# Adaptive-norm block: expert-routed linear attention and mixture-of-experts feed-forward

A Trainium2 kernel in raw Bass, and a series of changes to it. Each change is traced through the code, then its result is given.

The first block normalises and modulates `x`, routes the rows, puts them and their queries into `hq`, and lets the sync engine clear the DRAM buffer `hs` with `zero_rows`. In the second block gpsimd scatters each batch's rows into `hs` by `idxs`. Sync then loads one expert group at a time into a ring of four, and the tensor, scalar and vector engines compute chunked causal attention with the zero-padded buffers `vx` and `qx`. Results are stored over the first half of the `hs` rows, gathered back, weighed, normalised and added to `x_all`, and later blocks finish the feed-forward's routing and run its experts. Each engine has its own stream, batches run through `rounds` with a lag of up to three, and counted semaphores such as `s_scat`, `s_z`, `s_vz` and `s_os` order the engines and the DMAs.

## The inputs

The reference program's inputs, by name, type and shape:

~~~text
L0_attn_x: float32 [16, 512, 128]
L0_attn_gate_w: float32 [8, 128]
L0_attn_q_w: float32 [128, 128]
L0_attn_k_w: float32 [8, 128, 128]
L0_attn_v_w: float32 [8, 128, 128]
L0_attn_fmq1_w: float32 [16, 16]
L0_attn_fmq2_w: float32 [16, 16]
L0_attn_fmk1_w: float32 [16, 16]
L0_attn_fmk2_w: float32 [16, 16]
L0_attn_norm_w: float32 [16]
L0_attn_o_w: float32 [128, 128]
L0_ffn_lin0_w: float32 [128, 128]
L0_ffn_lin0_b: float32 [128]
L0_ffn_swi1_w1: float32 [128, 128]
L0_ffn_swi1_b1: float32 [128]
L0_ffn_swi1_w2: float32 [128, 128]
L0_ffn_swi1_b2: float32 [128]
L0_ffn_gate_w: float32 [8, 128]
L0_ffn_exp_w1: float32 [8, 128, 128]
L0_ffn_exp_w3: float32 [8, 128, 128]
L0_ffn_exp_w2: float32 [8, 128, 128]
L0_ffn_sh_w1: float32 [128, 256]
L0_ffn_sh_w3: float32 [128, 256]
L0_ffn_sh_w2: float32 [256, 128]
L0_ffn_lin1_w: float32 [128, 128]
L0_ffn_lin1_b: float32 [128]
L0_ffn_swi2_w1: float32 [128, 128]
L0_ffn_swi2_b1: float32 [128]
L0_ffn_swi2_w2: float32 [128, 128]
L0_ffn_swi2_b2: float32 [128]
L0_c: float32 [16, 128]
L0_wmod: float32 [128, 768]
~~~

## The kernel

This version passes the check below. Parts that the changes do not touch are left out, as marked.

~~~python
from contextlib import ExitStack
import concourse.bass as bass
from concourse import mybir
ALU = mybir.AluOpType
ACT = mybir.ActivationFunctionType
AX = mybir.AxisListType
F32 = mybir.dt.float32
F32R = mybir.dt.float32r
BF16 = mybir.dt.bfloat16
U32 = mybir.dt.uint32
I32 = mybir.dt.int32
P = 128
D = 128
NB = 16
S = 512
NT = S // P
TILES = NB * NT
E = 8
TOPA = 2
TOPF = 4
CAP = 256
H = 8
DK = 16
C = 64
NCH = CAP // C
ROW = 2 * D
G = NB * E
SH = 2
EPS = 1e-5
FAR = 1.0e6
LOW = -1.0e30
ZW = 1024
def bcast(ap, shape):
    return ap.to_broadcast(shape) if hasattr(ap, "to_broadcast") else ap.broadcast_to(shape)
def past(eng, semaphore, value):
    if not isinstance(value, int) or value > 0:
        eng.wait_ge(semaphore, value)
def adaln_block(nc, x, gate_wT, q_w, k_w, v_wT, fmT, norm_c, o_wT, lin0, lin0_b, s1w1, s1b1, s1w2, s1b2, fgateT,
                ew1, ew3, ew2, shw1, shw3, shw2, lin1, lin1_b, s2w1, s2b1, s2w2, s2b2, cT, wmod, out):
    ctx = ExitStack()
    with ctx:
        def sb(name, shape, dt=F32):
            return ctx.enter_context(nc.sbuf_tensor(name, shape, dt))
        def sem(name):
            return ctx.enter_context(nc.semaphore(name))
        hs = nc.dram_tensor("routed_rows", [G * CAP, ROW], F32, kind="Internal").ap()
        halves = hs.rearrange("r (k d) -> (r k) d", k=2)
        bank = [ctx.enter_context(nc.psum_tensor(f"bank{i}", [P, 512], F32)) for i in range(8)]
        x_all = sb("x_all", [P, TILES, D])
        hq = sb("hq", [P, TILES, ROW])
        ident = sb("ident", [P, P])
        identb = sb("identb", [P, P], BF16)
        headm = sb("headm", [P, P])
        parity = sb("parity", [P, 2])
        causal = sb("causal", [P, C])
        tri = sb("tri", [P, P], BF16)
        ones = sb("ones", [P, P], BF16)
        sel24 = sb("sel24", [3 * E, E, P], BF16)
        eslot = sb("eslot", [P, E])
        erow = sb("erow", [P, NB, E])
        mods = sb("mods", [P, 6, NB])
        gF = sb("gF", [P, E])
        mat = sb("mat", [P, 6, P])
        bias = sb("bias", [P, 6])
        w1s = sb("w1s", [P, E + SH, P])
        w3s = sb("w3s", [P, E + SH, P])
        w2s = sb("w2s", [P, E + SH, P])
        stats = sb("stats", [P, TILES, 6])
        mean = sb("mean", [P, TILES])
        rstd = sb("rstd", [P, TILES])
        lg = sb("lg", [P, TILES, E])
        wslot = sb("wslot", [P, TILES, TOPA])
        idxs = sb("idxs", [P, TILES, TOPA], U32)
        idxg = sb("idxg", [P, TILES, TOPA], U32)
        w24 = sb("w24", [P, TILES, 3 * E], BF16)
        pa = ExitStack()
        def pb(name, shape, dt=F32):
            return pa.enter_context(nc.sbuf_tensor(name, shape, dt))
        k1T = pb("k1T", [P, E, P])
        k2T = pb("k2T", [P, E, P])
        q1T = pb("q1T", [P, P])
        q2T = pb("q2T", [P, P])
        vT = pb("vT", [P, E, P])
        oT = pb("oT", [P, P])
        gA = pb("gA", [P, E])
        zero = pb("zero", [P, 1, ZW])
        ph = ExitStack()
        kw_raw = ph.enter_context(nc.sbuf_tensor("kw_raw", [P, E, P], F32))
        q_raw = ph.enter_context(nc.sbuf_tensor("q_raw", [P, P], F32))
        fm = ph.enter_context(nc.sbuf_tensor("fm", [P, 4, P], F32))
        cT_s = ph.enter_context(nc.sbuf_tensor("cT_s", [P, NB], F32))
        wmod_s = ph.enter_context(nc.sbuf_tensor("wmod_s", [P, 6 * P], F32))
        normc = ph.enter_context(nc.sbuf_tensor("normc", [P, 1], F32))
        sgn = ph.enter_context(nc.sbuf_tensor("sgn", [P, NB], F32))
        xh = ph.enter_context(nc.sbuf_tensor("xh", [P, 2, NT, D], F32))
        hT = ph.enter_context(nc.sbuf_tensor("hT", [P, 2, S], F32))
        q1s = ph.enter_context(nc.sbuf_tensor("q1s", [P, 2, S], F32))
        qT = ph.enter_context(nc.sbuf_tensor("qT", [P, 2, S], F32))
        tw = [ph.enter_context(nc.sbuf_tensor(f"tw{i}", [P, TILES, E], F32)) for i in range(4)]
        ta = [ph.enter_context(nc.sbuf_tensor(f"ta{i}", [P, TILES], F32)) for i in range(3)]
        selp = ph.enter_context(nc.sbuf_tensor("selp", [P, TILES, E], F32))
        selb = ph.enter_context(nc.sbuf_tensor("selb", [P, TILES, E], BF16))
        MASKS = 18
        NW0, NW1 = 7, 1 + 6 + 6 + 8
        EARLY = 2
# ... lines 106 to 109 left out
        s_zero = sem("zero_made")
        s_z = [sem("first_rows_zeroed"), sem("other_rows_zeroed")]
        s_silu = sem("c_silu")
        s_mod = sem("mod_product")
# ... lines 114 to 142 left out
        def norm_stats(dve, link, var, t):
            link(dve.tensor_tensor(mean[:, :], stats[:, :, 1], stats[:, :, 4], ALU.add))
            link(dve.tensor_scalar(mean[:, :], mean[:, :], 0.5, None, ALU.mult))
            link(dve.tensor_tensor(t, stats[:, :, 1], stats[:, :, 4], ALU.subtract))
            link(dve.tensor_tensor(t, t, t, ALU.mult))
# ... lines 148 to 157 left out
        with nc.Block() as block:
            @block.sync
            def _(sp):
                xv = x.rearrange("b (i p) d -> p (b i) d", p=P)
                q = TILES // 4
                for n in range(4):
                    sp.dma_start(x_all[:, n * q:(n + 1) * q, :], xv[:, n * q:(n + 1) * q, :]).then_inc(s_x[n], 16)
                    if n == 0:
                        for dst, src in ((cT_s[:, :], cT), (wmod_s[:, :], wmod), (q_raw[:, :], q_w),
                                         (fm[:, :, :], fmT.rearrange("f k c -> k f c")), (gA[:, :], gate_wT),
                                         (normc[:, :], norm_c), (kw_raw[:, :, :], k_w.rearrange("e k c -> k e c"))):
                            sp.dma_start(dst, src).then_inc(s_w0, 16)
                zr = CAP * E * ROW // (P * ZW)
                def zero_rows(b):
                    sp.dma_start(hs[b * CAP * E:(b + 1) * CAP * E, :].rearrange("(p r) w -> p (r w)", p=P)
                                 .rearrange("p (r w) -> p r w", w=ZW),
                                 zero[:, :, :].to_broadcast([P, zr, ZW])).then_inc(s_z[b >= EARLY], 16)
                sp.wait_ge(s_zero, 1)
                for b in range(EARLY):
                    zero_rows(b)
                for n, src in enumerate((lin0, s1w1, s1w2, lin1, s2w1, s2w2)):
                    sp.dma_start(mat[:, n, :], src).then_inc(s_w1, 16)
                for n, src in enumerate((lin0_b, s1b1, s1b2, lin1_b, s2b1, s2b2)):
                    sp.dma_start(bias[:, n:n + 1], src).then_inc(s_w1, 16)
                for dst, src in ((oT[:, :], o_wT), (gF[:, :], fgateT), (vT[:, :, :], v_wT.rearrange("e c k -> c e k")),
                                 (w1s[:, 0:E, :], ew1.rearrange("e d h -> d e h")),
                                 (w3s[:, 0:E, :], ew3.rearrange("e d h -> d e h")),
                                 (w2s[:, 0:E, :], ew2.rearrange("e h d -> h e d")),
                                 (w1s[:, E:E + SH, :], shw1.rearrange("d (s h) -> d s h", s=SH)),
                                 (w3s[:, E:E + SH, :], shw3.rearrange("d (s h) -> d s h", s=SH)),
                                 (w2s[:, E:E + SH, :], shw2.rearrange("(s h) d -> h s d", s=SH))):
                    sp.dma_start(dst, src).then_inc(s_w1, 16)
                for b in range(EARLY, NB):
                    zero_rows(b)
# ... lines 192 to 236 left out
            def _(act):
                act.wait_ge(s_w0, 16 * NW0)
                act.activation(cT_s[:, :], cT_s[:, :], ACT.Silu).then_inc(s_silu, 1)
                act.wait_ge(s_fold, 1)
                act.activation(q1T[:, :], bank[6][:, 0:P], ACT.Copy).then_inc(s_wcopy, 1)
                act.activation(q2T[:, :], bank[6][:, P:2 * P], ACT.Copy).then_inc(s_wcopy, 1)
                for e in range(E):
                    act.wait_ge(s_fold, 2 + e)
                    act.activation(k1T[:, e, :], bank[e % 4][:, 0:P], ACT.Copy)
                    act.activation(k2T[:, e, :], bank[e % 4][:, P:2 * P], ACT.Copy).then_inc(s_wcopy, 1)
                act.wait_ge(s_var, 1)
                act.activation(ta[1][:, :], ta[0][:, :], ACT.Sqrt).then_inc(s_sq, 1)
                act.wait_ge(s_mods, 1)
                def step(i, u, at):
                    if at < NB:
                        act.wait_ge(s_xT, i + 1)
                        act.activation(hT[:, u, :], bank[0][:, :], ACT.Identity, bias=mods[:, 0, bass.ds(i, 1)],
                                       scale=mods[:, 1, bass.ds(i, 1)]).then_inc(s_hT, 1)
                    if at:
                        act.wait_ge(s_hb, i)
                        act.activation(hq[:, bass.ds((i - 1) * NT, NT), 0:D],
                                       bank[6][:, :].rearrange("p (i d) -> p i d", d=D), ACT.Copy).then_inc(s_hqh, 1)
                    if at < NB:
                        act.wait_ge(s_qp, i + 1)
                        past(act, s_qf, i - 1)
                        act.activation(q1s[:, u, :], bank[2 + 2 * u][:, :], ACT.Copy).then_inc(s_q1, 1)
                    if at:
                        act.wait_ge(s_qb, i)
                        act.activation(hq[:, bass.ds((i - 1) * NT, NT), D:ROW],
                                       bank[7][:, :].rearrange("p (i d) -> p i d", d=D), ACT.Copy).then_inc(s_hqq, 1)
                steps(act, step)
                act.wait_ge(s_e0, 1)
                act.activation(tw[2][:, :, :], tw[2][:, :, :], ACT.Exp).then_inc(s_e1, 1)
            @block.tensor
            def _(pe):
# ... lines 272 to 281 left out
                for e in range(E):
                    if e >= 4:
                        pe.wait_ge(s_wcopy, 2 + e - 3)
                    pe.matmul(bank[e % 4][:, 0:2 * P], kw_raw[:, e, :], fm[:, 2:4, :].rearrange("p f c -> p (f c)"),
                              start=True, stop=True).then_inc(s_fold, 1)
                pe.wait_ge(s_wcopy, 2 + E)
                pe.wait_ge(s_mask, MASKS)
                pe.wait_ge(s_mods, 1)
                def step(i, u, at):
                    if at < NB:
                        pe.wait_ge(s_xh, i + 1)
                        past(pe, s_hT, i)
                        for k in range(NT):
                            mm = pe.transpose(bank[0][:, k * P:(k + 1) * P], xh[:, u, k, :], ident[:, :])
                        mm.then_inc(s_xT, 1)
                    if at:
                        past(pe, s_lg, i - 1)
                        for k in range(NT):
                            mm = pe.matmul(bank[1][:, k * E:(k + 1) * E], hT[:, 1 - u, k * P:(k + 1) * P], gA[:, :],
                                           start=True, stop=True)
                        mm.then_inc(s_lgp, 1)
                        past(pe, s_hqh, i - 1)
                        for k in range(NT):
                            mm = pe.transpose(bank[6][:, k * P:(k + 1) * P], hT[:, 1 - u, k * P:(k + 1) * P],
                                              ident[:, :])
                        mm.then_inc(s_hb, 1)
                    if at < NB:
                        pe.wait_ge(s_hT, i + 1)
                        past(pe, s_qf, i - 1)
                        pe.matmul(bank[2 + 2 * u][:, :], q1T[:, :], hT[:, u, :], start=True, stop=True)
                        pe.matmul(bank[3 + 2 * u][:, :], q2T[:, :], hT[:, u, :], start=True,
                                  stop=True).then_inc(s_qp, 1)
                    if at:
                        pe.wait_ge(s_qf, i)
                        past(pe, s_hqq, i - 1)
                        for k in range(NT):
                            mm = pe.transpose(bank[7][:, k * P:(k + 1) * P], qT[:, 1 - u, k * P:(k + 1) * P],
                                              ident[:, :])
                        mm.then_inc(s_qb, 1)
# ... lines 321 to 324 left out
                pe.matmul(bank[0][:, :], tri[:, :], flat, start=True, stop=True)
                pe.matmul(bank[1][:, :], ones[:, :], flat, start=True, stop=True).then_inc(s_cnt, 1)
            @block.vector
            def _(dve):
# ... lines 329 to 372 left out
                def step(i, u, at):
                    if at < NB - 1:
                        normalise(i + 1, 1 - u)
                    if at:
                        dve.wait_ge(s_lgp, i)
                        dve.tensor_copy(lg[:, bass.ds((i - 1) * NT, NT), :],
                                        bank[1][:, 0:NT * E].rearrange("p (i e) -> p i e", e=E)).then_inc(s_lg, 1)
                    if at < NB:
                        dve.wait_ge(s_q1, i + 1)
                        past(dve, s_qb, i - 1)
                        dve.scalar_tensor_tensor(out=qT[:, u, :], in0=bank[3 + 2 * u][:, :], scalar=DK ** -0.5,
                                                 in1=q1s[:, u, :], op0=ALU.mult, op1=ALU.mult).then_inc(s_qf, 1)
# ... lines 385 to 419 left out
                keep = left
                link(dve.tensor_scalar(keep, cnt, float(CAP), None, ALU.is_le))
                for i in range(NT):
                    link(dve.tensor_tensor(cb[:, :, i, :], erow[:, :, :], cb[:, :, i, :], ALU.subtract))
                for s, oh in enumerate((one, two)):
# ... lines 425 to 431 left out
                    link(dve.tensor_reduce(row, prod, AX.X, ALU.add))
                    link(dve.tensor_scalar(idxg[:, :, s], row, 2.0, None, ALU.mult))
                    link(dve.tensor_scalar(kept, kept, -FAR, FAR, ALU.mult, ALU.add))
                    link(dve.tensor_tensor(row, row, kept, ALU.add))
                    link(dve.tensor_copy(idxs[:, :, s], row))
        ph.close()
        ph = ExitStack()
        def tb(name, shape, dt=F32):
            return ph.enter_context(nc.sbuf_tensor(name, shape, dt))
        RING = 4
        AHEAD = 2
        srow = tb("srow", [P, NT, ROW])
        sidx = tb("sidx", [P, NT * TOPA], U32)
        rows = tb("rows", [P, RING, 2, ROW])
        turned = tb("turned", [P, RING, 2, 2 * P])
        k1s = tb("k1s", [P, 2 * P])
        kx = tb("kx", [P, NCH, 2, C])
        kr = tb("kr", [P, NCH - 1, P])
        vx = tb("vx", [P, 2, NCH, 4, 2, DK])
        att = tb("att", [P, NCH, 4, C])
        qx = tb("qx", [P, 2, NCH, 4, C])
        oTs = tb("oTs", [P, 2 * P])
        st = tb("st", [P, 3, P])
        ob = tb("ob", [P, 2, 2, P])
        s_scat = sem("rows_scattered")
        s_ld = [sem(f"rows_loaded{i}") for i in range(RING)]
        s_t = sem("rows_turned")
# ... lines 459 to 467 left out
        s_ve = sem("values_copied")
        s_vz = sem("zeros_between")
        s_s = sem("scores_ready")
        s_a = sem("scores_masked")
# ... lines 472 to 478 left out
        s_os = [sem("attended_stored0"), sem("attended_stored1")]
        gst = tb("gst", [P, NT * TOPA, D])
        gidx = tb("gidx", [P, NT * TOPA], U32)
        sqs = tb("sqs", [P, NT, D])
        ss = tb("ss", [P, NT * H])
# ... lines 484 to 490 left out
        bst = tb("bst", [P, NT, 6])
        mv = tb("mv", [P, NT, 2])
        v4 = tb("v4", [P, NT])
        r4 = tb("r4", [P, NT])
        t4 = tb("t4", [P, NT])
        s_g = sem("rows_gathered")
        s_gm = sem("gathered_weighed")
        s_cc = sem("combine_chain")
        s_on = sem("heads_normalised")
        s_onT = sem("heads_turned")
        s_onc = sem("heads_copied")
        s_y = sem("projected")
        s_yc = sem("gated")
        s_yT = sem("gated_turned")
        s_x2 = sem("residual_added")
        s_nc = sem("norm_chain")
        s_fx = sem("ff_normalised")
        s_fT = sem("ff_turned")
        s_fh = sem("ff_modulated")
        s_l0 = sem("ff_linear")
        s_l0c = sem("ff_linear_copied")
        s_w1 = sem("ff_gate_product")
        s_sg = sem("ff_gate")
        s_w2 = sem("ff_up_product")
        s_h2 = sem("ff_hidden")
        s_rl = sem("router_products")
        s_rlc = sem("router_copied")
        s_hk = sem("ff_hidden_kept")
        h_all = hq[:, :, D:ROW]
        LAG = 3
        def rounds(eng, batch, end):
            for b in range(LAG):
                batch(b, b)
            with eng.Fori(LAG, NB - 2) as b:
                batch(b, LAG)
            for b in range(NB - 2, end):
                batch(b, b)
        def there(at):
            return 0 <= at < NB
        with nc.Block() as block:
            @block.gpsimd
            def _(pool):
                def scatter(b, early=False):
                    past(pool, s_scat, 16 * NT * TOPA * b)
                    if early:
                        pool.wait_ge(s_z[0], 16 * EARLY)
                    else:
                        pool.wait_ge(s_z[1], 16 * (NB - EARLY))
                    pool.tensor_copy(srow[:, :, :], hq[:, bass.ds(b * NT, NT), :])
                    pool.tensor_copy(sidx[:, :], idxs[:, bass.ds(b * NT, NT), :]
                                     .rearrange("p i s -> p (i s)"))
                    pool.drain()
                    for i in range(NT):
                        for s in range(TOPA):
                            k = i * TOPA + s
                            pool.indirect_dma_start(hs, bass.IndirectOffsetOnAxis(sidx[:, k:k + 1], 0),
                                                    srow[:, i, :], None, bounds_check=G * CAP - 1,
                                                    oob_is_err=False).then_inc(s_scat, 16)
                pool.memset(vx[:, :, :, :, :, :], 0.0)
                pool.memset(qx[:, :, :, :, :], 0.0).then_inc(s_vz, 1)
                def gather(b):
                    for i in range(2):
                        pool.wait_ge(s_os[i], 16 * (E // 2) * (b + 1))
                    past(pool, s_gm, b)
                    pool.tensor_copy(gidx[:, :], idxg[:, bass.ds(b * NT, NT), :].rearrange("p i s -> p (i s)"))
                    pool.drain()
                    for k in range(NT * TOPA):
                        pool.indirect_dma_start(gst[:, k, :], None, halves,
                                                bass.IndirectOffsetOnAxis(gidx[:, k:k + 1], 0),
                                                bounds_check=2 * G * CAP - 1, oob_is_err=False).then_inc(s_g, 16)
                def batch(b, at):
                    if there(at - 3):
                        pool.wait_ge(s_h2, b - 2)
                        pool.tensor_copy(h_all[:, bass.ds((b - 3) * NT, NT), :],
                                         h2[:, :].rearrange("p (i d) -> p i d", d=D)).then_inc(s_hk, 1)
                    if there(at - 1):
                        gather(b - 1)
                    if there(at + EARLY):
                        scatter(b + EARLY)
                for b in range(EARLY):
                    scatter(b, early=True)
                rounds(pool, batch, NB + LAG)
                pool.wait_ge(s_scat, 16 * NT * TOPA * NB)
            @block.sync
            def _(sp):
                hv = hs.rearrange("(g a p) w -> g p a w", a=2, p=P)
                ov = hs[:, 0:D].rearrange("(g a p) d -> g p a d", a=2, p=P)
                def load(g, slot):
                    sp.dma_start(rows[:, slot, :, :], hv[g]).then_inc(s_ld[slot], 16)
                def batch(b, at):
                    last = at == NB - 1
                    for e in range(E):
                        g = b * E + e
                        if not last or e < E - AHEAD - RING:
                            sp.wait_ge(s_t, g + AHEAD + 1)
                            if e == E - AHEAD - RING:
                                sp.wait_ge(s_scat, 16 * NT * TOPA * (b + 2))
                            load(g + AHEAD + RING, (e + AHEAD) % RING)
                        sp.wait_ge(s_oe, g + 1)
                        sp.dma_start(ov[g], ob[:, e % 2, :, :]).then_inc(s_os[e % 2], 16)
                sp.wait_ge(s_scat, 16 * NT * TOPA)
                for e in range(RING):
                    load(e, e)
                for e in range(AHEAD):
                    sp.wait_ge(s_t, e + 1)
                    load(RING + e, e)
                rounds(sp, batch, NB)
                for i in range(2):
                    sp.wait_ge(s_os[i], 16 * G // 2)
            @block.scalar
            def _(act):
                def turn(n, e):
                    act.wait_ge(s_t, n + 1)
                    act.activation(turned[:, e % RING, :, :].rearrange("p a c -> p (a c)"), bank[2][:, :],
                                   ACT.Copy).then_inc(s_te, 1)
                def split_q(n, e):
                    for p in (0, 1):
                        r = slice(32 * p, 32 * p + 32)
                        ins = act.activation(qx[r, e % 2, :, p, :],
                                             turned[r, e % RING, 1, :].rearrange("r (n t) -> r n t", t=C), ACT.Copy)
                    ins.then_inc(s_qa, 1)
                def first_k(n):
                    act.wait_ge(s_k, n + 1)
                    past(act, s_kf, n)
                    act.activation(k1s[:, :], bank[5][:, 0:2 * P], ACT.Copy).then_inc(s_ke, 1)
                def keep_values(n, e):
                    act.wait_ge(s_v, n + 1)
                    for par in range(2):
                        r = slice(par * C, (par + 1) * C)
                        ins = act.activation(vx[r, e % 2, :, :, par, :],
                                             bank[6][r, 0:NCH * C].rearrange("r (n p d) -> r n p d", n=NCH, d=DK),
                                             ACT.Copy)
# ... lines 623 to 630 left out
                def output_rows(g, b, e):
                    act.wait_ge(s_ot, g + 1)
                    past(act, s_os[e % 2], 16 * (b * (E // 2) + e // 2))
                    act.activation(ob[:, e % 2, :, :].rearrange("p a c -> p (a c)"), bank[4][:, 0:2 * P],
                                   ACT.Copy).then_inc(s_oe, 1)
                def step(b, e):
                    if e == 0:
                        act.wait_ge(s_onT, b + 1)
                        act.activation(jt[:, :], bank[3][:, :], ACT.Copy).then_inc(s_onc, 1)
                    elif e == 1:
                        act.wait_ge(s_y, b + 1)
                        act.activation(jm[:, :], bank[3][:, :], ACT.Copy,
                                       scale=mods[:, 2, bass.ds(b, 1)]).then_inc(s_yc, 1)
                    elif e == 4:
                        act.wait_ge(s_fT, b + 1)
                        act.activation(jt[:, :], bank[3][:, :], ACT.Identity, bias=mods[:, 3, bass.ds(b, 1)],
                                       scale=mods[:, 4, bass.ds(b, 1)]).then_inc(s_fh, 1)
                    elif e == 5:
                        act.wait_ge(s_l0, b + 1)
                        act.activation(jm[:, :], bank[3][:, :], ACT.Identity, bias=bias[:, 0:1]).then_inc(s_l0c, 1)
                    elif e == 6:
                        act.wait_ge(s_w1, b + 1)
                        act.activation(js[:, :], bank[3][:, :], ACT.Silu, bias=bias[:, 1:2]).then_inc(s_sg, 1)
# ... lines 654 to 678 left out
                first_k(0)
                act.wait_ge(s_vz, 1)
                act.wait_ge(s_te, 1)
                split_q(0, 0)
# ... lines 683 to 686 left out
            def _(pe):
# ... lines 688 to 694 left out
                def keys(n, e):
                    pe.wait_ge(s_te, n + 1)
                    hT2 = turned[:, e % RING, 0, :]
                    pe.matmul(bank[5][:, 0:2 * P], k1T[:, e % E, :], hT2, start=True, stop=True)
                    pe.matmul(bank[5][:, 2 * P:4 * P], k2T[:, e % E, :], hT2, start=True, stop=True).then_inc(s_k, 1)
                def values(n, e):
                    vh = vT[:, e % E, :].rearrange("c (p r d) -> c r p d", r=2, d=DK)
# ... lines 702 to 754 left out
                def product(w, src):
                    return pe.matmul(bank[3][:, :], w, src, start=True, stop=True)
                def step(b, at, e):
                    if e == 0 and there(at):
                        pe.wait_ge(s_on, b + 1)
                        past(pe, s_h2, b)
                        turn_job(on[:, :, :].rearrange("p i d -> p (i d)")).then_inc(s_onT, 1)
                    elif e == 1 and there(at):
                        pe.wait_ge(s_onc, b + 1)
# ... lines 764 to 817 left out
            def _(dve):
                def k_features(n):
                    dve.wait_ge(s_ke, n + 1)
                    for par in range(2):
                        ins = dve.scalar_tensor_tensor(
                            out=kx[:, :, par, :], in0=bank[5][:, 2 * P:4 * P].rearrange("p (n t) -> p n t", t=C),
                            scalar=parity[:, par:par + 1], in1=k1s[:, :].rearrange("p (n t) -> p n t", t=C),
                            op0=ALU.mult, op1=ALU.mult)
                    ins.then_inc(s_kf, 1)
                def split_q(n, e):
                    dve.wait_ge(s_te, n + 1)
                    for p in (2, 3):
                        r = slice(32 * p, 32 * p + 32)
                        ins = dve.tensor_copy(qx[r, e % 2, :, p, :],
                                              turned[r, e % RING, 1, :].rearrange("r (n t) -> r n t", t=C))
                    ins.then_inc(s_qd, 1)
# ... lines 834 to 838 left out
                def sum_states(g, step):
                    if step == 0:
                        dve.wait_ge(s_st, g + 1)
                        dve.tensor_tensor(st[:, :, :], bank[7][:, 0:3 * P].rearrange("p (n d) -> p n d", d=P),
                                          headm[:, :].unsqueeze(1).to_broadcast([P, 3, P]), ALU.mult).then_inc(s_stm, 1)
                    else:
                        dve.wait_ge(s_stm, 2 * g + step)
                        dve.tensor_tensor(st[:, step, :], st[:, step, :], st[:, step - 1, :],
                                          ALU.add).then_inc(s_stm if step == 1 else s_ste, 1)
                combined, normed = [0], [0]
                COMBINE = 15
                NORM = 11
# ... lines 851 to 856 left out
                def combine(b, e):
                    def link(ins):
                        combined[0] += 1
                        ins.then_inc(s_cc, 1)
                        dve.wait_ge(s_cc, COMBINE * b + combined[0])
                    gv = gst[:, :, :].rearrange("p (i s) d -> p i s d", s=TOPA)
                    o = gv[:, :, 0, :]
                    if e == 4:
                        combined[0] = 0
                        dve.wait_ge(s_g, 16 * NT * TOPA * (b + 1))
                        w = wslot[:, bass.ds(b * NT, NT), :].rearrange("p i s -> p (i s)").unsqueeze(2)
                        link(dve.tensor_tensor(gst[:, :, :], gst[:, :, :], w.to_broadcast([P, NT * TOPA, D]), ALU.mult))
                    elif e == 5:
                        link(dve.tensor_tensor(o, o, gv[:, :, 1, :], ALU.add))
                        link(dve.tensor_tensor(sqs[:, :, :], o, o, ALU.mult))
                    elif e == 6:
                        link(dve.tensor_reduce(ss[:, :], sqs[:, :, :].rearrange("p i (h d) -> p (i h) d", d=DK),
                                               AX.X, ALU.add))
                        link(dve.tensor_scalar(ss[:, :], ss[:, :], 1.0 / DK, EPS, ALU.mult, ALU.add))
                        rsqrt(link, rr[:, :], ss[:, :], rt[:, :])
                        assert combined[0] == COMBINE
                    elif e == 7:
                        past(dve, s_onT, b)
                        r = rr[:, :].rearrange("p (i h) -> p i h", h=H)
                        dve.tensor_tensor(on[:, :, :].rearrange("p i (h d) -> p i h d", d=DK),
                                          o.rearrange("p i (h d) -> p i h d", d=DK),
                                          r.unsqueeze(3).to_broadcast([P, NT, H, DK]), ALU.mult).then_inc(s_on, 1)
                        dve.wait_ge(s_on, b + 1)
                        dve.sem_inc(s_gm, 1)
                def step(b, at, e):
                    def link(ins):
                        normed[0] += 1
                        ins.then_inc(s_nc, 1)
                        dve.wait_ge(s_nc, NORM * b + normed[0])
                    if e == 2 and there(at):
                        normed[0] = 0
                        dve.wait_ge(s_yT, b + 1)
                        xb = x_all[:, bass.ds(b * NT, NT), :]
                        dve.tensor_tensor(xb, bank[3][:, :].rearrange("p (i d) -> p i d", d=D), xb,
                                          ALU.add).then_inc(s_x2, 1)
                        dve.drain()
                        for i in range(NT):
                            dve.bn_stats(bst[:, i, :], x_all[:, b * NT + i, :])
                        dve.drain()
                        for i in range(NT):
                            dve.bn_aggr(mv[:, i, :], bst[:, i, :])
                        dve.drain()
                    elif e == 3:
                        if there(at - 1):
                            dve.wait_ge(s_rl, b)
                            dve.tensor_copy(lg[:, bass.ds((b - 1) * NT, NT), :],
                                            bank[3][:, 0:NT * E].rearrange("p (i e) -> p i e", e=E)).then_inc(s_rlc, 1)
                        if there(at):
                            link(dve.tensor_scalar(v4[:, :], mv[:, :, 1], EPS, None, ALU.add))
                            rsqrt(link, r4[:, :], v4[:, :], t4[:, :])
                            assert normed[0] == NORM
                            past(dve, s_h2, b)
                            for i in range(NT):
                                ins = dve.tensor_scalar(js[:, i * D:(i + 1) * D], x_all[:, b * NT + i, :],
                                                        mv[:, i, 0:1], r4[:, i:i + 1], ALU.subtract, ALU.mult)
                            ins.then_inc(s_fx, 1)
                    elif e == 7 and there(at):
                        dve.wait_ge(s_w2, b + 1)
                        dve.wait_ge(s_sg, b + 1)
                        past(dve, s_hk, b)
                        past(dve, s_rl, b)
                        dve.scalar_tensor_tensor(out=h2[:, :], in0=bank[3][:, :], scalar=bias[:, 2:3], in1=js[:, :],
                                                 op0=ALU.add, op1=ALU.mult).then_inc(s_h2, 1)
                def batch(b, at):
                    last = at == NB - 1
                    for e in range(E):
                        g = b * E + e
                        if there(at):
                            mask_scores(g, 0)
                            mask_scores(g, 1)
                            sum_states(g, 0)
                            sum_states(g, 1)
                            sum_states(g, 2)
                            if not last or e < E - 1:
                                split_q(g + 1, e + 1)
                                k_features(g + 1)
                        step(b - 2, at - 2, e)
                        if there(at - 1) and e >= 4:
                            combine(b - 1, e)
                dve.wait_ge(s_vz, 1)
                split_q(0, 0)
                k_features(0)
                rounds(dve, batch, NB + LAG)
        ph.close()
        pa.close()
        pf = ExitStack()
        w1p = pf.enter_context(nc.sbuf_tensor("w1p", [P, 2, E + SH, P], F32R))
        w3p = pf.enter_context(nc.sbuf_tensor("w3p", [P, 2, E + SH, P], F32R))
        w2p = pf.enter_context(nc.sbuf_tensor("w2p", [P, 2, E + SH, P], F32R))
        PASSES = ((0, 0), (1, 0), (0, 1))
        ph = ExitStack()
        fw = [tb(f"fw{i}", [P, TILES, E]) for i in range(4)]
        fa = [tb(f"fa{i}", [P, TILES]) for i in range(2)]
        s_c2 = sem("router_chain")
        s_x0 = sem("router_exponent_in")
        s_x1 = sem("router_exponent_out")
        s_wh = sem("high_parts")
        with nc.Block() as block:
            @block.gpsimd
            def _(pool):
                for n, (w, parts) in enumerate(((w1s, w1p), (w3s, w3p), (w2s, w2p))):
                    pool.wait_ge(s_wh, n + 1)
                    pool.tensor_tensor(parts[:, 1, :, :], w[:, :, :], parts[:, 0, :, :], ALU.subtract)
            @block.scalar
            def _(act):
                for w, parts in ((w1s, w1p), (w3s, w3p), (w2s, w2p)):
                    act.activation(parts[:, 0, :, :], w[:, :, :], ACT.Copy).then_inc(s_wh, 1)
                act.wait_ge(s_x0, 1)
                act.activation(fw[2][:, :, :], fw[2][:, :, :], ACT.Exp).then_inc(s_x1, 1)
            @block.vector
            def _(dve):
                count = [0]
                def link(ins):
                    count[0] += 1
                    ins.then_inc(s_c2, 1)
                    dve.wait_ge(s_c2, count[0])
                left, one, t, w = (v[:, :, :] for v in fw)
                m = fa[0][:, :]
                for k in range(TOPF):
                    src = lg[:, :, :] if k == 0 else left
                    pick(dve, link, src, one, t, m)
                    link(dve.scalar_tensor_tensor(out=left, in0=one, scalar=LOW, in1=src, op0=ALU.mult, op1=ALU.add))
                    if k == 0:
                        link(dve.tensor_copy(w, one))
                    else:
                        link(dve.tensor_tensor(w, w, one, ALU.add))
                link(dve.tensor_reduce(m, lg[:, :, :], AX.X, ALU.max))
                link(dve.tensor_tensor(t, lg[:, :, :], m.unsqueeze(2).to_broadcast([P, TILES, E]), ALU.subtract))
                dve.sem_inc(s_x0, 1)
                dve.wait_ge(s_x1, 1)
                link(dve.tensor_tensor(w, w, t, ALU.mult))
                link(dve.tensor_reduce(m, w, AX.X, ALU.add))
                link(dve.reciprocal(fa[1][:, :], m))
                link(dve.tensor_tensor(w, w, fa[1][:, :].unsqueeze(2).to_broadcast([P, TILES, E]), ALU.mult))
                for part in range(3):
                    piece = w24[:, :, part * E:(part + 1) * E]
                    link(dve.tensor_copy(piece, w))
                    if part < 2:
                        link(dve.tensor_tensor(w, w, piece, ALU.subtract))
# ... lines 1001 to 1014 left out
        TAIL = (2, 4, 6, 8)
        NU = E + SH
# ... lines 1017 to 1039 left out
        with nc.Block() as block:
            def pairs(eng, batch):
                for u in range(2):
                    batch(u, u, u == 0)
                with eng.Fori(1, NB // 2) as bb:
                    for u in range(2):
                        batch(2 * bb + u, u, False)
            @block.gpsimd
            def _(pool):
                def batch(b, u, first):
                    if u == 0:
                        pool.wait_ge(s_wt, b)
                    pool.tensor_copy(wst[:, u, :, :], w24[:, bass.ds(b * NT, NT), :]).then_inc(s_ws, 1)
                    past(pool, s_eg, NU * (b - 1))
                    h = h_all[:, bass.ds(b * NT, NT), :]
                    high, low = (hp[:, u, k, :].rearrange("p (i d) -> p i d", d=D) for k in range(2))
                    pool.tensor_copy(high, h)
                    pool.drain()
                    pool.tensor_tensor(low, h, high, ALU.subtract).then_inc(s_hl, 1)
                pairs(pool, batch)
            @block.sync
            def _(sp):
                ov = out.rearrange("b (i p) d -> b p i d", p=P)
                def batch(b, u):
                    sp.wait_ge(s_fin, b + 1)
                    sp.dma_start(ov[b], fin[:, u, :, :]).then_inc(s_out[u], 16)
                for u in range(2):
                    sp.sem_inc(s_out[u], 1)
                with sp.Fori(0, NB // 2) as bb:
                    for u in range(2):
                        batch(2 * bb + u, u)
                for u in range(2):
                    sp.wait_ge(s_out[u], 1 + 16 * (NB // 2))
            @block.tensor
            def _(pe):
# ... lines 1075 to 1102 left out
                def tail(b, step):
                    if step == 0:
                        pe.wait_ge(s_yk, b + 1)
                        pe.matmul(bank[7][:, :], mat[:, 3, :], ys[:, :], start=True, stop=True).then_inc(s_t1, 1)
                    elif step == 1:
                        pe.wait_ge(s_t1c, b + 1)
                        pe.matmul(bank[7][:, :], mat[:, 4, :], l1[:, :], start=True, stop=True).then_inc(s_t2, 1)
                    elif step == 2:
                        pe.wait_ge(s_t2c, b + 1)
                        pe.matmul(bank[7][:, :], mat[:, 5, :], l1[:, :], start=True, stop=True).then_inc(s_t3, 1)
                    else:
                        pe.wait_ge(s_t4, b + 1)
# ... lines 1115 to 1135 left out
            def _(act):
# ... lines 1137 to 1139 left out
                def tail(b, step):
# ... lines 1141 to 1146 left out
                    elif step == 2:
                        act.wait_ge(s_t3c, b + 1)
                        act.activation(t3[:, :], t2[:, :], ACT.Copy, scale=mods[:, 5, bass.ds(b, 1)]).then_inc(s_t4, 1)
                def high_part(b, n, free):
                    k = NU * b + n
# ... lines 1152 to 1182 left out
            def _(dve):
# ... lines 1184 to 1208 left out
                def tail(b, u, step):
# ... lines 1210 to 1213 left out
                    else:
                        dve.wait_ge(s_t5, b + 1)
                        dve.wait_ge(s_out[u], stored(b, u))
                        dve.tensor_tensor(fin[:, u, :, :], bank[7][:, :].rearrange("p (i d) -> p i d", d=D),
                                          x_all[:, bass.ds(b * NT, NT), :], ALU.add).then_inc(s_fin, 1)
                def stored(b, u):
                    return 1 + 8 * (b - u)
# ... lines 1221 to 1233 left out
def kernel(**inputs):
# ... lines 1235 to 1240 left out
    laid = {
        "x": a["attn_x"], "gate_wT": t(a["attn_gate_w"]), "q_w": a["attn_q_w"], "k_w": a["attn_k_w"],
        "v_wT": t(a["attn_v_w"]),
        "fmT": np.stack([np.tile(t(a[f"attn_fm{n}_w"]), (8, 8)) for n in ("q1", "q2", "k1", "k2")]),
        "norm_c": col(np.tile(a["attn_norm_w"], 8)), "o_wT": t(a["attn_o_w"]),
# ... lines 1246 to 1254 left out
    for name, v in laid.items():
        arrays[f"in_{name}"] = np.ascontiguousarray(v)
        args[name] = nc.dram_tensor(f"in_{name}", v.shape, mybir.dt.from_np(v.dtype), kind="ExternalInput").ap()
    args["out"] = nc.dram_tensor("out_0", (NB, S, D), F32, kind="ExternalOutput").ap()
# ... lines 1259 to 1262 left out
~~~

## The check

Each version is built for the chip and then run in the instruction-level simulator with its race detector on. The run must end, and the outputs must be finite and agree with the reference within bounds. A version can fail by a data race (a PSUM bank conflict among them), a semaphore race, a deadlock, NaN or inf, wrong values, a read of memory that it has not written, or a refusal by the build. The simulator fills memory that was never written with NaN and refuses most reads of bytes that still belong to an earlier tile.

## Change 1, to the kernel above

~~~diff
--- before.py
+++ after.py
@@ -530,12 +530,16 @@
         with nc.Block() as block:
             @block.gpsimd
             def _(pool):
-                def scatter(b, early=False):
-                    past(pool, s_scat, 16 * NT * TOPA * b)
-                    if early:
-                        pool.wait_ge(s_z[0], 16 * EARLY)
-                    else:
-                        pool.wait_ge(s_z[1], 16 * (NB - EARLY))
+                def scatter_tile(rows_of, places):
+                    pool.indirect_dma_start(hs, bass.IndirectOffsetOnAxis(places, 0), rows_of, None,
+                                            bounds_check=G * CAP - 1, oob_is_err=False).then_inc(s_scat, 16)
+                def scatter_early(b):
+                    for i in range(NT):
+                        for s in range(TOPA):
+                            t = b * NT + i
+                            scatter_tile(hq[:, t, :], idxs[:, t, s:s + 1])
+                def scatter(b):
+                    pool.wait_ge(s_scat, 16 * NT * TOPA * b)
                     pool.tensor_copy(srow[:, :, :], hq[:, bass.ds(b * NT, NT), :])
                     pool.tensor_copy(sidx[:, :], idxs[:, bass.ds(b * NT, NT), :]
                                      .rearrange("p i s -> p (i s)"))
@@ -543,11 +547,7 @@
                     for i in range(NT):
                         for s in range(TOPA):
                             k = i * TOPA + s
-                            pool.indirect_dma_start(hs, bass.IndirectOffsetOnAxis(sidx[:, k:k + 1], 0),
-                                                    srow[:, i, :], None, bounds_check=G * CAP - 1,
-                                                    oob_is_err=False).then_inc(s_scat, 16)
-                pool.memset(vx[:, :, :, :, :, :], 0.0)
-                pool.memset(qx[:, :, :, :, :], 0.0).then_inc(s_vz, 1)
+                            scatter_tile(srow[:, i, :], sidx[:, k:k + 1])
                 def gather(b):
                     for i in range(2):
                         pool.wait_ge(s_os[i], 16 * (E // 2) * (b + 1))
@@ -567,8 +567,10 @@
                         gather(b - 1)
                     if there(at + EARLY):
                         scatter(b + EARLY)
+                pool.wait_ge(s_z[0], 16 * EARLY)
                 for b in range(EARLY):
-                    scatter(b, early=True)
+                    scatter_early(b)
+                pool.wait_ge(s_z[1], 16 * (NB - EARLY))
                 rounds(pool, batch, NB + LAG)
                 pool.wait_ge(s_scat, 16 * NT * TOPA * NB)
             @block.sync
@@ -938,6 +940,8 @@
                         step(b - 2, at - 2, e)
                         if there(at - 1) and e >= 4:
                             combine(b - 1, e)
+                dve.memset(vx[:, :, :, :, :, :], 0.0)
+                dve.memset(qx[:, :, :, :, :], 0.0).then_inc(s_vz, 1)
                 dve.wait_ge(s_vz, 1)
                 split_q(0, 0)
                 k_features(0)
~~~

The first EARLY batches are scattered straight from `hq` and `idxs` by `scatter_early`, without staging or a wait on `s_scat`, the `s_z` waits move out of the scatters, and the vector engine zeroes `vx` and `qx`. Two things are to be checked: whether the zeros in `vx` and `qx` are complete before any copy into them, and whether `s_scat` at `16 * NT * TOPA` means that batch 0's rows have landed.

After its definitions the vector function issues `dve.memset(vx[:, :, :, :, :, :], 0.0)` and then `dve.memset(qx[:, :, :, :, :], 0.0).then_inc(s_vz, 1)`. The gpsimd pair is gone, so `s_vz` gets a single increment. The PSUM page of the Trainium skill makes VectorE's queue strict FIFO, so that increment stands behind both memsets. `act.wait_ge(s_vz, 1)` and `dve.wait_ge(s_vz, 1)` each precede `split_q(0, 0)`, so the zeros are complete.

One batch is `NT * TOPA` = 8 scatters of 16 increments, 128 in all. `scatter_early(0)` and `scatter_early(1)` issue sixteen scatters with no wait between the batches, so `s_scat` can climb to 256 before Pool first waits on it, in `scatter(2)`.

Sync needs only 128 at `sp.wait_ge(s_scat, 16 * NT * TOPA)`. The DMA page says the SDMA engines post their increments independently, and that a later DMA in flight can fill an earlier one's count. Batch 1 can therefore supply part of the 128 while a batch 0 row is still travelling. `load(e, e)`, which reads `hv[0]` to `hv[3]`, can then read stale rows: a semaphore race on `s_scat`.

Verdict: it fails with a semaphore race.

Result: the version failed with a semaphore race.

~~~text
SemaphoreRace: SP (I-1562) waits for semaphore $135 rows_scattered >= 128, which can be met by Pool (I-1163) (incremented it to 16), Pool (I-1166) (incremented it to 32), Pool (I-1169) (incremented it to 48), Pool (I-1172) (incremented it to 64), Pool (I-1175) (incremented it to 80), Pool (I-1178) (incremented it to 96), Pool (I-1181) (incremented it to 112), Pool (I-1184) (incremented it to 128) and also by Pool (I-1187) (incremented it to 144), Pool (I-1190) (incremented it to 160), Pool (I-1193) (incremented it to 176), Pool (I-1196) (incremented it to 192), Pool (I-1199) (incremented it to 208), Pool (I-1202) (incremented it to 224), Pool (I-1205) (incremented it to 240), Pool (I-1208) (incremented it to 256): on hardware the wait may pass after either.
~~~

## Change 2, to the kernel above

~~~diff
--- before.py
+++ after.py
@@ -530,12 +530,16 @@
         with nc.Block() as block:
             @block.gpsimd
             def _(pool):
-                def scatter(b, early=False):
-                    past(pool, s_scat, 16 * NT * TOPA * b)
-                    if early:
-                        pool.wait_ge(s_z[0], 16 * EARLY)
-                    else:
-                        pool.wait_ge(s_z[1], 16 * (NB - EARLY))
+                def scatter_tile(rows_of, places):
+                    pool.indirect_dma_start(hs, bass.IndirectOffsetOnAxis(places, 0), rows_of, None,
+                                            bounds_check=G * CAP - 1, oob_is_err=False).then_inc(s_scat, 16)
+                def scatter_early(b):
+                    for i in range(NT):
+                        for s in range(TOPA):
+                            t = b * NT + i
+                            scatter_tile(hq[:, t, :], idxs[:, t, s:s + 1])
+                def scatter(b):
+                    pool.wait_ge(s_scat, 16 * NT * TOPA * b)
                     pool.tensor_copy(srow[:, :, :], hq[:, bass.ds(b * NT, NT), :])
                     pool.tensor_copy(sidx[:, :], idxs[:, bass.ds(b * NT, NT), :]
                                      .rearrange("p i s -> p (i s)"))
@@ -567,8 +571,10 @@
                         gather(b - 1)
                     if there(at + EARLY):
                         scatter(b + EARLY)
+                pool.wait_ge(s_z[0], 16 * EARLY)
                 for b in range(EARLY):
-                    scatter(b, early=True)
+                    scatter_early(b)
+                pool.wait_ge(s_z[1], 16 * (NB - EARLY))
                 rounds(pool, batch, NB + LAG)
                 pool.wait_ge(s_scat, 16 * NT * TOPA * NB)
             @block.sync
@@ -938,6 +944,8 @@
                         step(b - 2, at - 2, e)
                         if there(at - 1) and e >= 4:
                             combine(b - 1, e)
+                dve.memset(vx[:, :, :, :, :, :], 0.0)
+                dve.memset(qx[:, :, :, :, :], 0.0).then_inc(s_vz, 1)
                 dve.wait_ge(s_vz, 1)
                 split_q(0, 0)
                 k_features(0)
~~~

`scatter_early` sends the first batches straight from `hq` and `idxs` with no wait on `s_scat`, the `s_z` waits are hoisted, and the vector engine clears `vx` and `qx` in addition to gpsimd. Two things are to be checked: whether `s_scat` at `16 * NT * TOPA` stands for batch 0's scatters alone, and whether `s_vz` at 1 covers every memset of `vx` and `qx`.

`scatter_early(0)` and `scatter_early(1)` issue 8 scatters each, 16 increments apiece, with no wait between them. Sixteen scatters in flight can bring `s_scat` to 256, while `sp.wait_ge(s_scat, 16 * NT * TOPA)` asks for 128. SDMA engines finish independently, so increments of batch 1 can help make up the 128. The value does not stand for batch 0 alone, which is a fault in the order of the loads.

`s_vz` also has two sources. Gpsimd keeps `pool.memset(vx[:, :, :, :, :, :], 0.0)` and the `qx` memset with its increment, and the vector engine adds the same pair. One increment of two meets both waiters. The vector function opens with `dve.memset(vx[:, :, :, :, :, :], 0.0)`, before `dve.wait_ge(s_vz, 1)`, so it writes the same 1024 floats per partition as Pool with no semaphore between the two engines.

This data race on `vx` is met first. It lies at the start of both streams, and Pool's memsets precede the early scatters whose completions sync counts. The two memsets write equal zeros, so on a chip their clash alone would change no byte.

Verdict: it fails with a data race.

Result: the version failed with a data race.

~~~text
RaceCondition: Single-core race (core 0)
WRITE(vx) without proper synchronization with prior op WRITE(vx) which is Pool instruction #25, but this WRITE is only synchronized with Pool instructions through #24.
Prior Instruction I-1160 :  PL Memset out=[dt.float32@vx_set:[[1024, 128], [1, 1024]]] mode=Const constant=0 
Current Instruction I-5879 : DVE Memset out=[dt.float32@vx_set:[[1024, 128], [1, 1024]]] mode=Const constant=0 
~~~

## Change 3, to the kernel above

~~~diff
--- before.py
+++ after.py
@@ -530,12 +530,17 @@
         with nc.Block() as block:
             @block.gpsimd
             def _(pool):
-                def scatter(b, early=False):
+                def scatter_tile(rows_of, places):
+                    pool.indirect_dma_start(hs, bass.IndirectOffsetOnAxis(places, 0), rows_of, None,
+                                            bounds_check=G * CAP - 1, oob_is_err=False).then_inc(s_scat, 16)
+                def scatter_early(b):
                     past(pool, s_scat, 16 * NT * TOPA * b)
-                    if early:
-                        pool.wait_ge(s_z[0], 16 * EARLY)
-                    else:
-                        pool.wait_ge(s_z[1], 16 * (NB - EARLY))
+                    for i in range(NT):
+                        for s in range(TOPA):
+                            t = b * NT + i
+                            scatter_tile(hq[:, t, :], idxs[:, t, s:s + 1])
+                def scatter(b):
+                    pool.wait_ge(s_scat, 16 * NT * TOPA * b)
                     pool.tensor_copy(srow[:, :, :], hq[:, bass.ds(b * NT, NT), :])
                     pool.tensor_copy(sidx[:, :], idxs[:, bass.ds(b * NT, NT), :]
                                      .rearrange("p i s -> p (i s)"))
@@ -567,8 +572,10 @@
                         gather(b - 1)
                     if there(at + EARLY):
                         scatter(b + EARLY)
+                pool.wait_ge(s_z[0], 16 * EARLY)
                 for b in range(EARLY):
-                    scatter(b, early=True)
+                    scatter_early(b)
+                pool.wait_ge(s_z[1], 16 * (NB - EARLY))
                 rounds(pool, batch, NB + LAG)
                 pool.wait_ge(s_scat, 16 * NT * TOPA * NB)
             @block.sync
@@ -938,6 +945,8 @@
                         step(b - 2, at - 2, e)
                         if there(at - 1) and e >= 4:
                             combine(b - 1, e)
+                dve.memset(vx[:, :, :, :, :, :], 0.0)
+                dve.memset(qx[:, :, :, :, :], 0.0).then_inc(s_vz, 1)
                 dve.wait_ge(s_vz, 1)
                 split_q(0, 0)
                 k_features(0)
~~~

`scatter_early` sends the first batches straight from `hq` and `idxs`, keeping its wait on `s_scat`, the `s_z` waits are hoisted, and the vector engine clears `vx` and `qx` besides gpsimd. Two things are to be checked: whether all memsets of `vx` and `qx` are finished once `s_vz` reads 1, and whether the early scatters have read `hq` before `h_all` is written over it.

Gpsimd still runs `pool.memset(vx[:, :, :, :, :, :], 0.0)` and `pool.memset(qx[:, :, :, :, :], 0.0).then_inc(s_vz, 1)` ahead of its scatters, and the vector engine now runs the same two. `s_vz` can reach 2 while both waiters ask for 1, so a reading of 1 means that one engine's `qx` memset is done and says nothing of the other's.

The writes themselves are not ordered either. `dve.memset(vx[:, :, :, :, :, :], 0.0)` is the vector function's first instruction in the block, before `dve.wait_ge(s_vz, 1)`. It covers the 1024 floats per partition that Pool's memset covers, and no semaphore stands between the two. That is a data race on `vx`, met before any copy and before the short count is used. Since both store 0.0, the clash alone would leave a chip's bytes right.

The early scatters read `hq` tiles 0 to 7. Pool first writes `h_all` in `batch(3, 3)`, after `scatter(2)` in `batch(0, 0)` has waited for `s_scat` at 256, all sixteen early scatters. That place holds, but the race on `vx` has already been met.

Verdict: it fails with a data race.

Result: the version failed with a data race.

~~~text
RaceCondition: Single-core race (core 0)
WRITE(vx) without proper synchronization with prior op WRITE(vx) which is Pool instruction #25, but this WRITE is only synchronized with Pool instructions through #24.
Prior Instruction I-1160 :  PL Memset out=[dt.float32@vx_set:[[1024, 128], [1, 1024]]] mode=Const constant=0 
Current Instruction I-5880 : DVE Memset out=[dt.float32@vx_set:[[1024, 128], [1, 1024]]] mode=Const constant=0 
~~~

## Change 4, to the kernel above

~~~diff
--- before.py
+++ after.py
@@ -530,12 +530,17 @@
         with nc.Block() as block:
             @block.gpsimd
             def _(pool):
-                def scatter(b, early=False):
+                def scatter_tile(rows_of, places):
+                    pool.indirect_dma_start(hs, bass.IndirectOffsetOnAxis(places, 0), rows_of, None,
+                                            bounds_check=G * CAP - 1, oob_is_err=False).then_inc(s_scat, 16)
+                def scatter_early(b):
                     past(pool, s_scat, 16 * NT * TOPA * b)
-                    if early:
-                        pool.wait_ge(s_z[0], 16 * EARLY)
-                    else:
-                        pool.wait_ge(s_z[1], 16 * (NB - EARLY))
+                    for i in range(NT):
+                        for s in range(TOPA):
+                            t = b * NT + i
+                            scatter_tile(hq[:, t, :], idxs[:, t, s:s + 1])
+                def scatter(b):
+                    pool.wait_ge(s_scat, 16 * NT * TOPA * b)
                     pool.tensor_copy(srow[:, :, :], hq[:, bass.ds(b * NT, NT), :])
                     pool.tensor_copy(sidx[:, :], idxs[:, bass.ds(b * NT, NT), :]
                                      .rearrange("p i s -> p (i s)"))
@@ -567,8 +572,10 @@
                         gather(b - 1)
                     if there(at + EARLY):
                         scatter(b + EARLY)
+                pool.wait_ge(s_z[0], 16 * EARLY)
                 for b in range(EARLY):
-                    scatter(b, early=True)
+                    scatter_early(b)
+                pool.wait_ge(s_z[1], 16 * (NB - EARLY))
                 rounds(pool, batch, NB + LAG)
                 pool.wait_ge(s_scat, 16 * NT * TOPA * NB)
             @block.sync
~~~

The first EARLY batches are scattered by `scatter_early` straight from `hq` and `idxs` instead of through `srow` and `sidx`, and each `s_z` wait is made once, outside the scatters. Two things are to be checked: whether the early scatters have read `hq` before the copies into `h_all` overwrite it, and whether every scatter still follows the zeroing of the `hs` rows that it writes.

`scatter_early(0)` and `scatter_early(1)` read `hq[:, t, :]` for `t` 0 to 7 in sixteen scatters, 16 increments each, 256 in all. Pool overwrites part of `hq` through `h_all` when `there(at - 3)` holds, first in `batch(3, 3)`. In the same stream `batch(0, 0)` has already run `scatter(2)`, which waits for `s_scat` at 16 * 8 * 2 = 256. By the DMA page the full count means every transfer has landed, so its source has been read. Later batches are copied into `srow` by Pool itself, followed by `pool.drain()`.

`zero_rows(0)` and `zero_rows(1)` raise `s_z[0]` to 32, and Pool waits for 32 before `scatter_early(0)`. The other fourteen raise `s_z[1]` to 224, awaited before `rounds`. Every scatter of batches 2 to 15 is issued inside `rounds`, from `batch(0, 0)` on, so each follows the zeroing of its rows.

`scatter_early(1)` keeps `past(pool, s_scat, 16 * NT * TOPA * b)`, a wait for 128. Batch 1 starts only once batch 0's eight scatters have landed, so sync's wait for 128 still means batch 0.

Verdict: it passes the check.

Result: the version passed the check.

## Change 5, on top of change 4

~~~diff
--- before.py
+++ after.py
@@ -548,11 +548,7 @@
                     for i in range(NT):
                         for s in range(TOPA):
                             k = i * TOPA + s
-                            pool.indirect_dma_start(hs, bass.IndirectOffsetOnAxis(sidx[:, k:k + 1], 0),
-                                                    srow[:, i, :], None, bounds_check=G * CAP - 1,
-                                                    oob_is_err=False).then_inc(s_scat, 16)
-                pool.memset(vx[:, :, :, :, :, :], 0.0)
-                pool.memset(qx[:, :, :, :, :], 0.0).then_inc(s_vz, 1)
+                            scatter_tile(srow[:, i, :], sidx[:, k:k + 1])
                 def gather(b):
                     for i in range(2):
                         pool.wait_ge(s_os[i], 16 * (E // 2) * (b + 1))
@@ -945,6 +941,8 @@
                         step(b - 2, at - 2, e)
                         if there(at - 1) and e >= 4:
                             combine(b - 1, e)
+                dve.memset(vx[:, :, :, :, :, :], 0.0)
+                dve.memset(qx[:, :, :, :, :], 0.0).then_inc(s_vz, 1)
                 dve.wait_ge(s_vz, 1)
                 split_q(0, 0)
                 k_features(0)
~~~

The memsets of `vx` and `qx`, with the increment of `s_vz`, move from gpsimd to the vector engine, and `scatter` issues its DMAs through `scatter_tile`. Two things are to be checked: whether the zeros in `vx` and `qx` are in place before the scalar and vector engines copy data into them, and whether `scatter_tile` gives the same rows, indices, bounds and `s_scat` increments as the call it replaces.

The vector function now begins with `dve.memset(vx[:, :, :, :, :, :], 0.0)`, then `dve.memset(qx[:, :, :, :, :], 0.0).then_inc(s_vz, 1)`, then `dve.wait_ge(s_vz, 1)`. With the gpsimd pair deleted, `s_vz` receives exactly one increment and each buffer has one engine clearing it. An increment attached to an engine instruction fires on its completion, and the PSUM page gives VectorE a strict FIFO queue, so 1 means both memsets are done. The vector engine's `split_q(0, 0)` comes after its own wait. On the scalar engine `act.wait_ge(s_vz, 1)` stands before `split_q(0, 0)`, and `first_k(0)` ahead of it writes only `k1s`. The zeros are in place before the copies, `keep_values` into `vx` included, since the two waits stand where they stood in the passing kernel.

`scatter_tile(srow[:, i, :], sidx[:, k:k + 1])` binds `rows_of` to the staged row and `places` to the index column `k = i * TOPA + s`. Its body issues `pool.indirect_dma_start` on `hs`, axis 0, with `bounds_check=G * CAP - 1`, `oob_is_err=False` and `then_inc(s_scat, 16)`, the replaced arguments one for one. A batch still adds 8 * 16 = 128, so the waits at 128 * `b` keep their meaning.

Verdict: it passes the check.

Result: the version passed the check.

## Change 6, on top of change 5

~~~diff
--- before.py
+++ after.py
@@ -552,7 +552,7 @@
                 def gather(b):
                     for i in range(2):
                         pool.wait_ge(s_os[i], 16 * (E // 2) * (b + 1))
-                    past(pool, s_gm, b)
+                    past(pool, s_onT, b)
                     pool.tensor_copy(gidx[:, :], idxg[:, bass.ds(b * NT, NT), :].rearrange("p i s -> p (i s)"))
                     pool.drain()
                     for k in range(NT * TOPA):
@@ -568,10 +568,8 @@
                         gather(b - 1)
                     if there(at + EARLY):
                         scatter(b + EARLY)
-                pool.wait_ge(s_z[0], 16 * EARLY)
                 for b in range(EARLY):
                     scatter_early(b)
-                pool.wait_ge(s_z[1], 16 * (NB - EARLY))
                 rounds(pool, batch, NB + LAG)
                 pool.wait_ge(s_scat, 16 * NT * TOPA * NB)
             @block.sync
@@ -941,8 +939,6 @@
                         step(b - 2, at - 2, e)
                         if there(at - 1) and e >= 4:
                             combine(b - 1, e)
-                dve.memset(vx[:, :, :, :, :, :], 0.0)
-                dve.memset(qx[:, :, :, :, :], 0.0).then_inc(s_vz, 1)
                 dve.wait_ge(s_vz, 1)
                 split_q(0, 0)
                 k_features(0)
~~~

`gather` waits on `s_onT` in place of `s_gm`, the gpsimd waits on `s_z` are removed, and so are the vector memsets of `vx` and `qx` with their `s_vz` increment. Two things are to be checked: whether every scatter into `hs` is still ordered after the zeroing by `zero_rows`, and whether `vx` and `qx` are still zeroed and `s_vz` still reaches 1.

Sync issues `zero_rows(0)` and `zero_rows(1)` on `s_z[0]`, then 21 weight loads, then `zero_rows(2)` to `zero_rows(15)` on `s_z[1]`, 14 * 16 = 224 increments. With both `s_z` waits deleted, the gpsimd function of the second block waits only on `s_scat`, `s_os`, `s_onT` and `s_h2`. In `batch(0, 0)` only `scatter(2)` runs. It waits for `s_scat` at 256, the sixteen early scatters, which says nothing about `s_z[1]`. It then stages batch 2 and issues writes into the region that `zero_rows(2)` clears, rows 4096 to 6143.

The zeroing went out on sync's queue and the scatter goes out on Pool's. The DMA page states that only an awaited completion semaphore orders two DMAs. A zero can land after a scattered row and wipe it: a data race on `hs`.

The deleted memsets also carried the `s_vz` increment, so `act.wait_ge(s_vz, 1)` and `dve.wait_ge(s_vz, 1)` never open and the buffers stay uncleared. That deadlock shows only once every engine has parked. `scatter(2)` needs neither the scalar nor the vector engine, so the race is met first.

Verdict: it fails with a data race.

Result: the version failed with a data race.

~~~text
RaceCondition: Single-core race (core 0)
WRITE(routed_rows) without proper synchronization with prior op WRITE(routed_rows) that updates other_rows_zeroed to 16, but this WRITE only waited on other_rows_zeroed >= 0. Both are SDMA packets (numbered per (queue, engine) ring, over the whole run, in the order their producers registered them): prior is packets on HWDGE queue of SP (qSPDynamicHW) engines 0,1,2,3,4,5,6,7,8,9,10,11,12,13,14,15 (#31 on engine 0); current is packet #16 on SWDGE queue 0 (qPoolDynamic) engine 0: different DMA queues, and nothing but a waited semaphore orders packets across queues. Remedy: wait the earlier DMA's  [cut]
[cut]
~~~
